# A change to a kernel

A Trainium2 kernel in raw Bass. Each change is traced through the code before it is run; then its result is given, and at the end why.

## The inputs

From the reference program:

~~~python
kernel_name = 'mk_recurrent_d2_jaxref_r8_f7e1cc'
~~~

The reference program's inputs, by name, type and shape:

~~~text
L0_attn_x: float32 [4, 256, 256]
L0_attn_Wq: float32 [256, 256]
L0_attn_Wk: float32 [256, 256]
L0_attn_Wv: float32 [256, 256]
L0_attn_Wo: float32 [256, 256]
L0_ffn_router_weight: float32 [16, 256]
L0_ffn_router_bias: float32 [16]
L0_ffn_gate_up_proj: float32 [16, 256, 512]
L0_ffn_gate_up_proj_bias: float32 [16, 512]
L0_ffn_down_proj: float32 [16, 256, 256]
L0_ffn_down_proj_bias: float32 [16, 256]
L1_attn_Wqk: float32 [256, 256]
L1_attn_bqk: float32 [256]
L1_attn_Wv: float32 [256, 256]
L1_attn_bv: float32 [256]
L1_attn_Wu: float32 [256, 256]
L1_attn_bu: float32 [256]
L1_attn_Wo: float32 [256, 256]
L1_attn_bo: float32 [256]
L1_attn_ln_g: float32 [256]
L1_attn_ln_b: float32 [256]
L1_ffn_router_w: float32 [256, 32]
L1_ffn_w_gate: float32 [32, 256, 96]
L1_ffn_w_up: float32 [32, 256, 96]
L1_ffn_w_down: float32 [32, 96, 256]
L1_ffn_ws_gate: float32 [256, 512]
L1_ffn_ws_up: float32 [256, 512]
L1_ffn_ws_down: float32 [512, 256]
~~~

## The kernel

This version passes the check below. Parts that the changes do not touch are left out, as marked.

~~~python
import concourse.bass as bass
from concourse import mybir
from contextlib import ExitStack
P = 128
D = 256
KD = D // P
TOK = 1024
NTT = TOK // P
TOPK = 4
HEADS, DH = 16, 16
BATCH, SEQ = 4, 256
HALF = 8
MASKED = 1.0e30
E0, F0 = 16, 256
E1, F1 = 32, 96
SH = 512
LIMIT, ALPHA = 7.0, 1.702
EPS = 1e-5
def tiles_needed(experts):
# ... lines 20 to 26 stand in the diff
    p, f = np.arange(P)[:, None], np.arange(P)[None, :]
# ... lines 28 to 34 stand in the diff
    freq = (np.float32(1.0) / np.float32(10000.0) ** (np.arange(half, dtype=np.float32) / np.float32(half))).astype(np.float32)
    for t in range(SEQ // P):
        ang = ((p + t * P).astype(np.float32) * freq[None, :]).astype(np.float32)
        co, si = np.cos(ang), np.sin(ang)
        for w, scale in ((0, -np.float32(DH) ** -0.5), (1, 1.0)):
            at = 2 * DH * t + DH * w
            c[:, C_COS + at:C_COS + at + DH] = np.concatenate([co, co], axis=1) * np.float32(scale)
            c[:, C_SIN + at:C_SIN + at + DH] = np.concatenate([-si, si], axis=1) * np.float32(scale)
    c[:, C_PMOD:C_PMOD + 1] = p % 32
    return c
def build_program(nc, x, consts, wqkv0, wo0, wr0, rb0, gub0, dnb0, gu0, dn0,
                  wqvu1, b768, wo1, lnrow, bo1, wr1, gu1, dn1, wsgu, wsdn, out):
    f32, f32r, bf16, i32, u32 = mybir.dt.float32, mybir.dt.float32r, mybir.dt.bfloat16, mybir.dt.int32, mybir.dt.uint32
    ALU, ACT, AX = mybir.AluOpType, mybir.ActivationFunctionType, mybir.AxisListType
    ctx = ExitStack()
    with ctx:
        def sb(name, shape, dt=f32):
            return ctx.enter_context(nc.sbuf_tensor(name, shape, dt))
# ... lines 53 to 55 left out
        ys_dram = [nc.dram_tensor(f"sorted_rows{n}", (nt * P, D), f32, kind="Internal").ap()
                   for n, nt in ((0, NT0), (1, NT1))]
        cst = sb("cst", [P, C_END])
        ident = cst[:, C_ID:C_ID + P]
        iota = cst[:, C_IOTA:C_IOTA + P]
# ... lines 61 to 68 stand in the diff
        big = sb("experts", [P, E0 * KD * 2 * F0 + E0 * KD * D])
        GU0 = E0 * KD * 2 * F0
        GU1 = E1 * KD * 2 * F1
        gu0_sb, dn0_sb = big[:, 0:GU0], big[:, GU0:]
# ... lines 73 to 90 left out
        xr = sb("xr", [P, NTT, D])
        xn = sb("xn", [P, NTT, D])
        att = sb("att", [P, 8192])
        til = sb("til", [P, 5120])
# ... lines 95 to 101 stand in the diff
        kvb = til[:, 0:512].rearrange("p (s g n) -> p s g n", s=2, g=2)
        xnT1 = att[:, 6144:8192].rearrange("p (k t) -> p k t", k=KD)
        rows1 = att[:, 0:6144].rearrange("p (w t n) -> p w t n", w=3, t=NTT)
        rowsig = xn[:, 0:2, :]
        q1T = xn[:, :, :].rearrange("p t n -> p (t n)").rearrange("p (g t) -> p g t", g=2)
        xg = til[:, 0:1024].rearrange("p (s n) -> p s n", s=4)
        xgT = til[:, 1024:1536].rearrange("p (s k t) -> p s k t", s=2, k=KD)
        gbuf = til[:, 1536:2048].rearrange("p (s n) -> p s n", s=2)
        ubuf = til[:, 2048:2560].rearrange("p (s n) -> p s n", s=2)
        sig = til[:, 2560:3072].rearrange("p (s n) -> p s n", s=2)
# ... lines 112 to 119 stand in the diff
        ftanh = xn[:, 0:2, :]
        fsil = xn[:, 2:4, :]
        shg = big[:, 6144:10240].rearrange("p (h m t) -> p h m t", h=2, m=4)
        shs = til[:, 2048:3072].rearrange("p (s t) -> p s t", s=2)
        a1T = til[:, 3072:3584].rearrange("p (s k t) -> p s k t", s=2, k=KD)
        fbuf = til[:, 3584:4096].rearrange("p (s n) -> p s n", s=2)
        fsig = til[:, 512:1024].rearrange("p (s n) -> p s n", s=2)
# ... lines 127 to 131 left out
        bmat = til[:, 2048:4096].rearrange("p (s k n) -> p s k n", s=4, k=TOPK)
        cg = rou[:, 0:2048].rearrange("p (s k n) -> p s k n", s=2, k=TOPK)
        csum0 = til[:, 4096:4608]
        csum = rou[:, 2048:2560]
        vst = rou[:, 2048:3072].rearrange("p (s t h d) -> p s t h d", s=2, t=2, h=HALF)
        cf = rou[:, 2560:3072].rearrange("p (s n) -> p s n", s=2)
        rtmp = rou[:, 3072:3584].rearrange("p (w h d) -> p w h d", w=2, d=DH)
        gub_f, dnb_f, bsp = til[0:96, 0:512], til[0:96, 512:768], til[0:96, 768:1024].bitcast(bf16)
# ... lines 140 to 165 left out
        wtile = sb("wtile", [P, NT1])
        texcol = sb("texcol", [P, 1])
        nmr = sb("nmr", [P, NTT])
        texi = sb("texi", [P, P], i32)
# ... lines 170 to 176 stand in the diff
        s_x = [sem(f"x_in{h}") for h in range(2)]
        s_cst, s_wr, s_bias, s_wqkv, s_wo0, s_w0, s_w1, s_wqvu1, s_small1, s_tab1 = map(sem, (
            "cst_in", "wr_in", "bias_in", "wqkv_in", "wo_in", "experts0_in", "experts1_in", "wqvu1_in",
            "small1_in", "tables1_in"))
        s_cbf = sem("casts_done")
# ... lines 182 to 185 left out
        class Layer:
            def __init__(self, n):
                self.n, self.E, self.F, self.NT = n, (E0, E1)[n], (F0, F1)[n], (NT0, NT1)[n]
# ... lines 189 to 208 left out
                self.xg_full = [sem(f"gathered{n}_{j}") for j in range(4)]
# ... lines 210 to 221 left out
                self.y_ready = sem(f"weighted_ready{n}")
                self.y_stored = [sem(f"weighted_stored{n}_{j}") for j in range(4)]
                self.icol4 = sem(f"index_rows{n}")
                self.cg_full = [sem(f"four_rows{n}_{j}") for j in range(2)]
                if n == 1:
                    self.cg_read = sem("four_rows_read")
                    self.f_ready = sem("expert_sum_ready")
# ... lines 229 to 239 stand in the diff
        s_nmr = sem("shift_ready")
        s_a1h = sem("a1_normalised")
        s_rst = sem("rope_steps")
        s_bn1, s_a1n, s_rowm, s_qe, s_f1, s_gate1 = map(sem, (
# ... lines 244 to 251 left out
        def run_steps(total, body, stages):
            for u in range(min(lag for lag, _, _ in stages), total + max(lag for lag, _, _ in stages)):
                for lag, every, work in stages:
                    v = u - lag
                    if v % every == 0 and 0 <= v < total:
                        work(v // every, v // every % (body // every))
        def run_tiles(s, stages, rows=()):
            body = 8 if s.n else 4
            def slot4(work):
# ... lines 261 to 268 stand in the diff
        @block.sync
        def _(sp):
            x_rows = x.rearrange("(t p) d -> p t d", p=P)
            for h, t in enumerate((slice(0, 4), slice(4, 8))):
                sp.dma_start(xr[:, t, :], x_rows[:, t, :]).then_inc(s_x[h], 16)
            sp.dma_start(cst[:, :], consts).then_inc(s_cst, 16)
# ... lines 275 to 280 left out
            def load_experts0(c):
                e = slice(c * 4, c * 4 + 4)
# ... lines 283 to 290 left out
            def store_tiles(s):
                rows = ys_dram[s.n].rearrange("(t p) d -> t p d", p=P)
                def store(t, j):
                    sp.wait_ge(s.y_ready, t + 1)
                    sp.dma_start(rows[t], ybuf[:, j, :]).then_inc(s.y_stored[j], 16)
# ... lines 296 to 308 left out
            sp.wait_ge(L[0].y_done, NT0)
# ... lines 310 to 326 left out
        def _(po):
            chain = [0]
            def link(ins):
                chain[0] += 1
                ins.then_inc(s_pool, 1)
# ... lines 332 to 358 left out
            def rotate(i, tt, n):
                ct, st = (cst[:, c + 2 * DH * tt:c + 2 * DH * (tt + 1)].rearrange("p (w d) -> p w d", w=2) for c in (C_COS, C_SIN))
                raw = qk_raw[:, bass.ds(i, 1), :].rearrange("p o (w h d) -> p (o w) h d", w=2, d=DH)
                half = DH // 2
                def wide(a, lo, hi):
                    return a[:, :, lo:hi].unsqueeze(2).broadcast_to([P, 2, HEADS, hi - lo])
                po.tensor_tensor(rtmp[:, :, :, 0:half], raw[:, :, :, half:DH], wide(st, 0, half), ALU.mult).then_inc(s_rst, 1)
                po.tensor_tensor(rtmp[:, :, :, half:DH], raw[:, :, :, 0:half], wide(st, half, DH), ALU.mult).then_inc(s_rst, 1)
                po.wait_ge(s_rst, n * 3 + 2)
                po.tensor_tensor(raw, raw, wide(ct, 0, DH), ALU.mult).then_inc(s_rst, 1)
                po.wait_ge(s_rst, n * 3 + 3)
                po.tensor_tensor(raw, raw, rtmp[:, :, :, :], ALU.add).then_inc(s_rope, 1)
                po.wait_ge(s_rope, n + 1)
            def gather_back(s, i, j):
                po.tensor_copy(idx4[:, j, :], slotu[s.n][:, bass.ds(i * TOPK, TOPK)]).then_inc(s.icol4, 1)
                po.wait_ge(s.icol4, i + 1)
                for k in range(TOPK):
                    po.indirect_dma_start(cg[:, j, k, :], None, ys_dram[s.n],
                                          bass.IndirectOffsetOnAxis(ap=idx4[:, j, k:k + 1], axis=0))\
# ... lines 378 to 385 left out
            for full, part, n in ((gub_f, gub_bf, 2 * F0), (dnb_f, dnb_bf, D)):
                for j in range(3):
                    rows = slice(32 * j, 32 * j + E0)
                    for m in range(j):
                        link(po.tensor_tensor(bsp[rows, 0:n], full[rows, :], ones_e[rows, 0:1].broadcast_to([E0, n]), ALU.mult))
                        link(po.tensor_tensor(full[rows, :], full[rows, :], bsp[rows, 0:n], ALU.subtract))
                    link(po.tensor_tensor(part[rows, :], full[rows, :], ones_e[rows, 0:1].broadcast_to([E0, n]), ALU.mult))
# ... lines 393 to 425 stand in the diff
                po.tensor_copy(idx4[:, j, :], slotu[0][:, bass.ds(b * 2 * TOPK + j * TOPK, TOPK)]).then_inc(L[0].icol4, 1)
                po.wait_ge(L[0].icol4, b * 2 + j + 1)
# ... lines 428 to 443 stand in the diff
            gather_back(L[1], 0, 0)
            for i in range(NTT):
                j = i % 2
                if i + 1 < NTT:
                    gather_back(L[1], i + 1, 1 - j)
                po.wait_ge(L[1].cg_full[j], 64 * (i // 2 + 1))
                po.tensor_tensor(csum.rearrange("p (k n) -> p k n", k=2), cg[:, j, 0:2, :], cg[:, j, 2:4, :], ALU.add)\
                  .then_inc(L[1].cg_read, 1)
                po.wait_ge(L[1].cg_read, i + 1)
                po.tensor_tensor(f1r[:, i, :], csum[:, 0:D], csum[:, D:2 * D], ALU.add).then_inc(s_f1, 1)
                po.wait_ge(s_f1, i + 1)
        @block.scalar
        def _(ac):
            ac.wait_ge(s_dve, 1)
            ac.activation(rstd[:, 0:1], ones_e[:, 0:1], ACT.Sqrt)
            def norm_and_turn(s):
                ac.wait_ge(s.ve_ready, 1)
                ac.activation(sd[:, :], sd[:, :], ACT.Sqrt).then_inc(s.sd_ready, 1)
                for i in range(NTT):
                    ac.wait_ge(s.xT_done, i + 1)
                    ac.activation(s.xnT[:, :, i * P:(i + 1) * P],
                                  ps[:, i % 2, 0:D].rearrange("p (k t) -> p k t", k=KD), ACT.Copy)\
                      .then_inc(s.xnT_ready, 1)
            def top_exp(s):
                ac.wait_ge(s.wexp_in, 1)
                ac.activation(wraw[:, :, :], wraw[:, :, :], ACT.Exp).then_inc(s.wexp_out, 1)
            def tiles(s):
                ac.wait_ge(s.idx_ready, 1)
                def turn(t, j):
# ... lines 473 to 475 left out
                    ac.activation(xgT[:, j % 2, :, :], ps[:, j % 2, 0:D].rearrange("p (k t) -> p k t", k=KD), ACT.Copy)\
                      .then_inc(s.xgT_ready, 1)
                def gate(t, j):
                    if s.n == 0:
                        ac.wait_ge(s.g_ready, t + 1)
                        ac.activation(sig[:, j % 2, 0:s.F], gbuf[:, j % 2, :], ACT.Sigmoid, scale=ALPHA)\
# ... lines 482 to 488 left out
                def weigh(t, j):
# ... lines 490 to 492 left out
                    ac.activation(ybuf[:, j, :], ps[:, 6 + j % 2, 0:D], ACT.Copy, scale=wtile[:, t:t + 1])\
                      .then_inc(s.y_ready, 1)
                def row_sigmoid(i, j):
# ... lines 496 to 498 left out
                    ac.activation(rowsig, rows1[:, 1:3, bass.ds(i, 1), :].rearrange("p w o n -> p (w o) n"), ACT.Sigmoid)\
# ... lines 500 to 504 left out
            def qkv0(i):
                ac.wait_ge(L[0].qkv_done, i + 1)
                b0 = 4 + 2 * (i % 2)
                ac.activation(qk_raw[:, i, :], ps[:, b0, :], ACT.Copy).then_inc(L[0].qkv_read, 1)
                ac.activation(v_rows[:, i, :], ps[:, b0 + 1, 0:D], ACT.Copy).then_inc(L[0].qkv_read, 1)
            qkv0(0)
            top_exp(L[0])
            for i in range(1, NTT):
                qkv0(i)
# ... lines 514 to 549 stand in the diff
                b0 = 4 + 2 * (i % 2)
                ac.activation(att[:, 0:6144].rearrange("p (w t n) -> p w t n", w=3, t=NTT)[:, :, i, :],
                              psf[:, b0 * 512:b0 * 512 + 3 * D].rearrange("p (w n) -> p w n", w=3), ACT.Copy)\
                  .then_inc(L[1].qkv_read, 1)
# ... lines 554 to 559 left out
            for b in range(BATCH):
                ac.activation(qexp[:, 2 * b:2 * b + 2, :], q1r[:, 2 * b:2 * b + 2, :], ACT.Exp).then_inc(s_qe, 1)
# ... lines 562 to 566 left out
            for what, n in MIXED:
                if what == "up":
                    shared(n)
                elif what == "keys":
                    ac.wait_ge(s_qT1, n + 1)
                    ac.activation(q1T[:, :, n * SEQ:(n + 1) * SEQ], ps[:, 4 + n % 2, :].rearrange("p (g t) -> p g t", g=2), ACT.Copy)\
                      .then_inc(s_qT1r, 1)
                else:
                    ac.wait_ge(s_o1, n + 1)
                    ac.activation(a1r[:, 2 * n:2 * n + 2, :], ps[:, 6 + n % 2, :].rearrange("p (t n) -> p t n", t=2), ACT.Copy)\
# ... lines 577 to 581 left out
            for i in range(NTT):
                ac.activation(a1r[:, i, :], a1r[:, i, :], ACT.Identity, bias=nmr[:, i:i + 1], scale=rstd[:, i:i + 1])\
# ... lines 584 to 597 left out
        def _(pe):
            now = [pe.alloc_register(f"expert_now{j}") for j in range(4)]
            before = [pe.alloc_register(f"expert_before{j}") for j in range(4)]
            def turn_and_route(s):
                pe.wait_ge(s_cst, 16)
                pe.wait_ge(s_wr if s.n == 0 else s_small1, 32 if s.n == 0 else 48)
                for i in range(NTT + 1):
                    if i < NTT:
# ... lines 606 to 608 left out
                        for k in range(KD):
                            mm = pe.transpose(ps[:, i % 2, k * P:(k + 1) * P], xn[:, i, k * P:(k + 1) * P], ident)
# ... lines 611 to 617 left out
            def project(s, i):
# ... lines 619 to 626 left out
                for n0, n1 in ((0, 512), (512, 768)):
                    for k in range(KD):
                        mm = pe.matmul(psf[:, b0 * 512 + n0:b0 * 512 + n1], s.xnT[:, k, i * P:(i + 1) * P],
                                       wqkv_sb[:, k, n0:n1], start=(k == 0), stop=(k == KD - 1))
# ... lines 631 to 637 stand in the diff
                for j in range(NTT - 1):
                    n = NTT - 1 - j
                    pe.matmul(out3[:, j + 1:NTT, :], ones_bf[:, :], cnt[:, j, :].unsqueeze(1).broadcast_to([P, n, s.E]),
# ... lines 641 to 644 left out
            def tile_experts(s):
                pe.wait_ge(s.m_ready, 2)
                pe.matmul(ps[:, 3, 384:384 + P], texcol[:, :].broadcast_to([P, P]), ident, start=True, stop=True).then_inc(s.rank_done, 1)
# ... lines 648 to 653 left out
            def tiles(s):
# ... lines 655 to 667 left out
                def turn(t, j):
# ... lines 669 to 671 left out
                    for k in range(KD):
                        mm = pe.transpose(ps[:, j % 2, k * P:(k + 1) * P], xg[:, j, k * P:(k + 1) * P], ident)
                    mm.then_inc(s.xgT_done, 1)
                def up(t, j):
# ... lines 676 to 683 left out
                    for k in range(KD):
                        mm = pe.matmul(ps[:, b0, 0:w], xgT[:, j % 2, k, :], gu[:, bass.ds(e * (KD * w) + k * w, w)],
                                       start=(s.n == 1 and k == 0), stop=(k == KD - 1))
                    mm.then_inc(s.gu_done, 1)
                def turn_h(t, j):
# ... lines 689 to 693 left out
                    for k in range(s.KF):
                        mm = pe.transpose(ps[0:s.FP, 4 + j % 2, k * P:(k + 1) * P], hbuf[:, j % 2, k * s.FP:(k + 1) * s.FP], ident)
                    mm.then_inc(s.hT_done, 1)
                def down(t, j):
                    e = pe.snap((now if j == 0 else before)[j], min_val=0, max_val=s.E - 1)
                    if t >= 2:
                        pe.wait_ge(s.y_ready, t - 1)
                    if s.n == 0:
                        pe.matmul(ps[:, 6 + j % 2, 0:D], selc[:, t:t + 1].broadcast_to([96, P]), dnb_bf[:, :],
                                  start=True, stop=False)
                    pe.wait_ge(s.hT_ready, t + 1)
                    for k in range(s.KF):
                        mm = pe.matmul(ps[:, 6 + j % 2, 0:D], hT[0:s.FP, j % 2, k, :],
                                       dn[0:s.FP, bass.ds(e * (s.KF * D) + k * D, D)],
# ... lines 708 to 717 left out
            for i in range(NTT):
                place(L[0], i)
            for i in range(4, NTT):
# ... lines 721 to 786 stand in the diff
            def project0(tt):
# ... lines 788 to 803 stand in the diff
            project(L[1], 1)
            rank(L[1])
            for i in range(2, 5):
# ... lines 807 to 831 left out
            def keys_values(b):
                if b == 0:
                    pe.wait_ge(L[1].y_ready, NT1)
# ... lines 835 to 839 left out
                for g in range(2):
                    for tt in range(2):
                        mm = pe.transpose(ps[:, 4 + b % 2, g * SEQ + tt * P:g * SEQ + (tt + 1) * P],
# ... lines 843 to 867 left out
            for i in range(NTT + 1):
                if i < NTT:
# ... lines 870 to 873 left out
                    for k in range(KD):
                        mm = pe.transpose(ps[:, 6 + i % 2, k * P:(k + 1) * P], a1r[:, i, k * P:(k + 1) * P], ident)
# ... lines 876 to 887 left out
        def _(ve):
            chain = [0]
            def link(ins):
                chain[0] += 1
                ins.then_inc(s_dve, 1)
                ve.wait_ge(s_dve, chain[0])
            def normalise(s):
                if s.n == 0:
                    for i in range(NTT):
                        if i % 4 == 0:
                            ve.wait_ge(s_x[i // 4], 16)
                        ins = ve.bn_stats(bnst[:, i, :], xr[:, i, :])
                    link(ins)
                for i in range(NTT):
                    ins = ve.bn_aggr(mv[:, i, :], bnst[:, i, :])
                link(ins)
# ... lines 904 to 910 stand in the diff
                for i in range(NTT):
                    ve.tensor_scalar(xn[:, i, :], xr[:, i, :], mv[:, i, 0:1], rstd[:, i:i + 1], ALU.subtract, ALU.mult)\
                      .then_inc(s.xn_ready, 1)
            def route(s):
# ... lines 915 to 922 left out
                if s.n == 0:
                    link(ve.tensor_tensor(lg, out_l, rb0_sb[:, :].unsqueeze(1).broadcast_to([P, NTT, E]), ALU.add))
                else:
                    link(ve.tensor_copy(lg, out_l))
                for i in range(NTT):
                    ins = ve.max(top[:, i, :], lg[:, i, :])
                link(ins)
                ve.tensor_tensor(wraw[:, :, :], top[:, :, 0:TOPK], top[:, :, 0:1].broadcast_to([P, NTT, TOPK]), ALU.subtract)\
                  .then_inc(s.wexp_in, 1)
                for i in range(NTT):
                    ins = ve.max_index(topi[:, i, :], top[:, i, :], lg[:, i, :])
                link(ins)
                link(ve.tensor_copy(topf[:, :, :], topi[:, :, 0:TOPK]))
                oh2 = oh[:, 0:NTT * TOPK * E].rearrange("p (n e) -> p n e", e=E)
                link(ve.tensor_tensor(oh2, iota[:, 0:E].unsqueeze(1).broadcast_to([P, NTT * TOPK, E]),
                                      topf[:, :, :].rearrange("p t k -> p (t k)").unsqueeze(2).broadcast_to([P, NTT * TOPK, E]),
                                      ALU.is_equal))
                with nc.allow_low_precision("zeros and ones: a token's four experts differ"):
                    ve.tensor_reduce(mcnt[:, 0:NTT * E].rearrange("p (t e) -> p t e", e=E), ohv.rearrange("p t k e -> p t e k"),
                                     AX.X, ALU.add).then_inc(s.m_ready, 1)
                ve.wait_ge(s.wexp_out, 1)
                link(ve.tensor_reduce(wsum[:, :], wraw[:, :, :], AX.X, ALU.add))
                link(ve.reciprocal(wsum[:, :], wsum[:, :]))
                link(ve.tensor_tensor(wtop[:, :, :], wraw[:, :, :], wsum[:, :].unsqueeze(2).broadcast_to([P, NTT, TOPK]), ALU.mult))
                ve.wait_ge(s.rank_done, 1)
                link(ve.tensor_scalar(nti[:, 0:E], ps[:, 3, 256:256 + E], float(P - 1), None, ALU.add))
# ... lines 949 to 965 left out
                for i in range(NTT):
# ... lines 967 to 971 left out
                    ve.tensor_tensor(eq4[:, i % 4, :, 0:NT], iota[:, 0:NT].unsqueeze(1).broadcast_to([P, TOPK, NT]),
                                     tqf[:, pick].unsqueeze(2).broadcast_to([P, TOPK, NT]), ALU.is_equal).then_inc(s.eq_ready, 1)
# ... lines 974 to 980 left out
            def tiles(s):
                F = s.F
                def gate(t, j):
                    ve.wait_ge(s.gu_done, t + 1)
                    g, u = ps[:, 2 + j % 2, 0:F], ps[:, 2 + j % 2, F:2 * F]
                    if s.n == 0:
# ... lines 987 to 989 left out
                        ve.scalar_tensor_tensor(out=ubuf[:, j % 2, :], in0=ubuf[:, j % 2, :], scalar=1.0, in1=gbuf[:, j % 2, :],
                                                op0=ALU.add, op1=ALU.mult).then_inc(s.h1_ready, 1)
                        ve.wait_ge(s.h1_ready, t + 1)
                        ve.wait_ge(s.sig_ready, t + 1)
                    else:
                        ve.wait_ge(s.sig_ready, t + 1)
                        ve.tensor_tensor(gbuf[:, j % 2, 0:F], sig[:, j % 2, 0:F], g, ALU.mult).then_inc(s.h1_ready, 1)
# ... lines 997 to 999 left out
                    if s.n == 0:
                        ve.tensor_tensor(hbuf[:, j % 2, :], ubuf[:, j % 2, :], sig[:, j % 2, :], ALU.mult).then_inc(s.h_ready, 1)
                    else:
                        ve.tensor_tensor(hbuf[:, j % 2, 0:F], gbuf[:, j % 2, 0:F], u, ALU.mult).then_inc(s.h_ready, 1)
# ... lines 1004 to 1009 left out
                def row_bias(w):
                    def work(i, j):
                        row = rows1[:, w, bass.ds(i, 1), :].rearrange("p o n -> p (o n)")
                        ve.tensor_tensor(row, row, b768_sb[:, w * D:(w + 1) * D], ALU.add).then_inc(s_z, 1)
                    return work
                def row_silu(i, j):
                    ve.wait_ge(s_e, i + 1)
                    vu = rows1[:, 1:3, bass.ds(i, 1), :].rearrange("p w o n -> p (w o) n")
                    ve.tensor_tensor(vu, vu, rowsig, ALU.mult).then_inc(s_rowm, 1)
                if s.n == 1:
                    ve.wait_ge(s.qkv_read, NTT)
                run_tiles(s, [(2, 1, turned), (1, 1, gate)],
                          [(0, 8, row_bias(0)), (1, 8, row_bias(1)), (2, 8, row_bias(2)), (5, 8, row_silu)])
            link(ve.memset(ones_e[:, :], 1.0))
            ve.memset(ones_bf[:, :], 1.0).then_inc(s_cbf, 1)
# ... lines 1025 to 1039 stand in the diff
                ve.reciprocal(rec[:, :, :], o[:, :, :, DH]).then_inc(s_rec, 1)
                ve.wait_ge(s_rec, n + 1)
                ve.tensor_tensor(ost.rearrange("p t (h d) -> p t h d", d=DH), o[:, :, :, 0:DH],
                                 rec[:, :, :].unsqueeze(3).broadcast_to([P, 2, HALF, DH]), ALU.mult).then_inc(s_on, 1)
            def total(j):
                def work(b, _):
                    ve.wait_ge(L[0].cg_full[j], b * 64 + 64)
                    ve.wait_ge(s_f, b * 2 + j + 2)
                    ve.tensor_tensor(csum0.rearrange("p (k n) -> p k n", k=2), cg[:, j, 0:2, :], cg[:, j, 2:4, :], ALU.add)\
                      .then_inc(s_fp, 1)
                    ve.wait_ge(s_fp, b * 2 + j + 1)
                    ve.tensor_tensor(fsum[:, j, :], csum0[:, 0:D], csum0[:, D:2 * D], ALU.add).then_inc(s_f, 1)
                return work
            def gate0(b, j):
                ve.wait_ge(s_fe, b + 1)
                ve.scalar_tensor_tensor(out=fsil, in0=ftanh, scalar=1.0, in1=fsum, op0=ALU.add, op1=ALU.mult).then_inc(s_sil, 1)
            def residual(b, j):
                ve.wait_ge(s_sil, b + 1)
                ve.wait_ge(s_wo, b + 1)
                ve.scalar_tensor_tensor(out=fsil, in0=fsil, scalar=0.5, in1=ps[:, 7, :].rearrange("p (t n) -> p t n", t=2),
                                        op0=ALU.mult, op1=ALU.mult).then_inc(s_s, 1)
            def add_residual(b, j):
                ve.wait_ge(s_s, b + 1)
                rows = xr[:, bass.ds(b * 2, 2), :]
                ve.tensor_tensor(rows, rows, fsil, ALU.add).then_inc(s_x1, 1)
            def row_stats(b, j):
                ve.wait_ge(s_x1, b + 1)
                for tt in range(2):
# ... lines 1068 to 1076 stand in the diff
            tiles(L[1])
            def elu(b):
                two = slice(2 * b, 2 * b + 2)
                ve.wait_ge(s_qe, b + 1)
                link(ve.tensor_scalar(qexp[:, two, :], qexp[:, two, :], 1.0, -1.0, ALU.min, ALU.add))
                ve.scalar_tensor_tensor(out=q1r[:, two, :], in0=q1r[:, two, :], scalar=0.0, in1=qexp[:, two, :],
                                        op0=ALU.max, op1=ALU.add).then_inc(s_row1, 1)
            def shared(n):
                ve.wait_ge(s_shsig, n + 1)
                link(ve.tensor_tensor(shs[:, n % 2, :], shs[:, n % 2, :], ps[:, n % 2, :], ALU.mult))
                ve.tensor_tensor(shg[:, n // 4, n % 4, :], shs[:, n % 2, :], ps[:, 2 + n % 2, :], ALU.mult).then_inc(s_shr, 1)
            elu(0)
            elu(1)
            for what, n in MIXED:
# ... lines 1091 to 1094 left out
                elif what == "keys":
# ... lines 1096 to 1098 left out
                    ve.tensor_tensor(kvb[:, n % 2, :, :], ps[:, 6 + n % 2, 0:D].rearrange("p (g n) -> p g n", g=2),
                                     bdiag.unsqueeze(1).broadcast_to([P, 2, P]), ALU.mult).then_inc(s_kvr, 1)
                else:
                    ve.wait_ge(s_a1, n + 1)
                    for tt in range(2):
                        ins = ve.bn_stats(bnst[:, 2 * n + tt, :], a1r[:, 2 * n + tt, :])
                    ins.then_inc(s_bn1, 1)
            ve.wait_ge(s_bn1, BATCH)
            for i in range(NTT):
                ins = ve.bn_aggr(mv[:, i, :], bnst[:, i, :])
            link(ins)
            ve.tensor_scalar(sd[:, :], mv[:, :, 1], EPS, None, ALU.add).then_inc(L[1].ve_ready, 1)
            ve.wait_ge(L[1].sd_ready, 2)
            link(ve.reciprocal(rstd[:, :], sd[:, :]))
            ve.scalar_tensor_tensor(out=nmr[:, :], in0=mv[:, :, 0], scalar=-1.0, in1=rstd[:, :], op0=ALU.mult, op1=ALU.mult)\
              .then_inc(s_nmr, 1)
            def mark(ins):
                chain[0] += 1
                ins.then_inc(s_dve, 1)
# ... lines 1118 to 1121 left out
                done["scale", i] = mark(ve.tensor_tensor(a1r[:, i, :], a1r[:, i, :], lng_sb, ALU.mult))
            def affine_shift(i):
                ve.wait_ge(s_dve, done["scale", i])
                done["shift", i] = mark(ve.tensor_tensor(a1r[:, i, :], a1r[:, i, :], lnb_sb[:, :], ALU.add))
            def affine_gate(i):
                ve.wait_ge(s_dve, done["shift", i])
                ve.tensor_tensor(a1r[:, i, :], a1r[:, i, :], u1r[:, i, :], ALU.mult).then_inc(s_a1n, 1)
            def finish_bias(i):
                ve.wait_ge(s_wo1, i + 1)
                ve.tensor_tensor(fbuf[:, i % 2, :], ps[:, i % 2, 0:D], bo1_sb, ALU.add).then_inc(s_s1, 1)
# ... lines 1132 to 1135 left out
            def finish_add(i):
                ve.wait_ge(s_dve, done["gate", i])
                ve.tensor_tensor(xr[:, i, :], xr[:, i, :], fbuf[:, i % 2, :], ALU.add).then_inc(L[1].g_done, 1)
# ... lines 1139 to 1143 left out
            for i in range(NTT + 2):
                if i < NTT:
                    ve.wait_ge(s_sdn, i + 1)
                    ve.wait_ge(s_f1, i + 1)
                    ve.tensor_tensor(f1r[:, i, :], f1r[:, i, :], ps[:, 4 + i % 2, 0:D], ALU.add).then_inc(L[1].f_ready, 1)
                if 1 <= i <= NTT:
                    ve.wait_ge(L[1].fsig_ready, i)
                    ve.tensor_tensor(f1r[:, i - 1, :], f1r[:, i - 1, :], fsig[:, (i - 1) % 2, :], ALU.mult).then_inc(s_gate1, 1)
# ... lines 1152 to 1156 left out
def kernel(**inputs):
# ... lines 1158 to 1161 left out
    def rows(w):
# ... lines 1163 to 1198 left out
~~~

## The check

Each version is built for the chip and then run in the instruction-level simulator with its race detector on. The run must end, and the outputs must be finite and agree with the reference within bounds. A version can fail by a data race, a semaphore race, a deadlock, NaN or inf, wrong values, a read of memory that it has not written, or a refusal by the build. The simulator fills memory that was never written with NaN and refuses most reads of bytes that still belong to an earlier tile.

## Change 1, to the kernel above

~~~diff
--- before.py
+++ after.py
@@ -20,7 +20,7 @@
     return TOK * TOPK // P + experts - 1
 NT0, NT1 = tiles_needed(E0), tiles_needed(E1)
 C_ID, C_IOTA, C_TOK, C_MASK, C_TRI, C_BD, C_COS, C_SIN, C_PMOD, C_END = (
-    0, 128, 256, 264, 392, 520, 648, 712, 776, 777)
+    0, 128, 256, 264, 520, 648, 776, 840, 904, 905)
 def constants():
     import numpy as np
     c = np.zeros((P, C_END), np.float32)
@@ -28,7 +28,7 @@
     c[:, C_ID:C_ID + P] = p == f
     c[:, C_IOTA:C_IOTA + P] = f
     c[:, C_TOK:C_TOK + NTT] = p + P * np.arange(NTT)[None, :]
-    c[:, C_MASK:C_MASK + P] = np.where(f > p, MASKED, 0.0)
+    c[:, C_MASK + P:C_MASK + 2 * P] = np.where(f > p, MASKED, 0.0)
     c[:, C_TRI:C_TRI + P] = p < f
     c[:, C_BD:C_BD + P] = p // DH == f // DH
     half = DH // 2
@@ -61,8 +61,7 @@
         tokid = cst[:, C_TOK:C_TOK + NTT]
         bdiag = cst[:, C_BD:C_BD + P]
         pmod = cst[:, C_PMOD:C_PMOD + 1]
-        ident_bf = sb("ident_bf", [P, P], bf16)
-        mask_bf = sb("mask_bf", [P, P], bf16)
+        maskz = cst[:, C_MASK:C_MASK + 2 * P]
         tri_bf = sb("tri_bf", [P, P], bf16)
         ones_bf = sb("ones_bf", [P, P], bf16)
         ones_e = sb("ones_e", [P, E1])
@@ -95,7 +94,6 @@
         qk_raw = att[:, 0:4096].rearrange("p (t n) -> p t n", t=NTT)
         v_rows = att[:, 4096:6144].rearrange("p (t n) -> p t n", t=NTT)
         xnT0 = att[:, 6144:8192].rearrange("p (k t) -> p k t", k=KD)
-        parts = [a.rearrange("p (t w h n) -> p t w h n", t=2, w=2, h=HALF) for a in (att[:, 6144:8192], til[:, 0:2048])]
         ost = xn[:, 6:7, :].rearrange("p o (t n) -> p (o t) n", t=2)
         q1r, v1r, u1r = (att[:, 2048 * n:2048 * (n + 1)].rearrange("p (t n) -> p t n", t=NTT)
                          for n in range(3))
@@ -112,8 +110,8 @@
         hbuf = til[:, 3072:3584].rearrange("p (s n) -> p s n", s=2)
         hT = til[:, 3584:4096].rearrange("p (s k t) -> p s k t", s=2, k=KD)
         ybuf = til[:, 4096:5120].rearrange("p (s n) -> p s n", s=4)
-        pr = til[:, 2048:2816].rearrange("p (s n) -> p s n", s=2)
-        prT = til[:, 2816:3584].rearrange("p (s n) -> p s n", s=2)
+        pr = [til[:, 384 * n:384 * (n + 1)] for n in range(6)]
+        prT = [til[:, 384 * n:384 * (n + 1)] for n in range(6, 9)] + [att[:, 6144 + 384 * n:6144 + 384 * (n + 1)] for n in range(5)]
         otb = til[:, 3584:4096]
         oTs = xn[:, 4:6, :]
         fsum = til[:, 4608:5120].rearrange("p (t n) -> p t n", t=2)
@@ -170,7 +168,7 @@
         selc = sb("selc", [96, NT0], bf16)
         idx4 = sb("idx4", [P, 2, TOPK], u32)
         stk = sb("stk", [P, 2, 2, SEQ])
-        mxs = sb("mxs", [P, 4, 2])
+        mxs = sb("mxs", [P, 6, 2])
         rec = sb("rec", [P, 2, HALF])
         ps = ctx.enter_context(nc.psum_tensor("ps", [P, 8, 512], f32))
         psf = ps[:, :, :].rearrange("p b n -> p (b n)")
@@ -229,11 +227,11 @@
                     self.fsig_ready = sem("expert_sum_sigmoid")
                     self.g_done = sem("block_rows_ready")
         L = [Layer(0), Layer(1)]
-        (s_rope, s_hl, s_hi, s_vst, s_stkT, s_stk, s_sc, s_mx, s_exp, s_pT, s_pTr, s_pTa, s_pv, s_otr, s_oa, s_rec, s_on,
+        (s_rope, s_vst, s_stkT, s_stk, s_sc, s_mx, s_exp, s_pT, s_pTr, s_pTa, s_pv, s_otr, s_oa, s_rec, s_on,
          s_oT, s_oTr, s_wo, s_s, s_fp, s_f, s_fe, s_sil) = map(sem, (
-            "rope_done", "parts_ready", "high_parts_ready", "v_columns_ready", "stack_turned",
+            "rope_done", "v_columns_ready", "stack_turned",
             "stack_ready", "scores_done", "min_ready", "probs_ready", "probsT_done", "probsT_ready", "probsT_ready_act", "half_attended",
-            "attnT_read", "attn_turned_back", "recip_ready", "attn_ready", "attnT_done", "attnT_ready",
+            "attn_copied", "attn_turned_back", "recip_ready", "attn_ready", "attnT_done", "attnT_ready",
             "wo_done", "s_read", "pair_sums", "expert_sum", "half_tanh", "gated"))
         s_x1 = sem("x1_ready")
         s_x1n = sem("x1_stats")
@@ -261,8 +259,8 @@
                 return lambda t, j: work(t, t % 4)
             tile_stages = [(lag, every, slot4(work)) for lag, every, work in stages]
             run_steps(s.NT, body, tile_stages + (list(rows) if s.n else []))
-        def run_heads(stages):
-            run_steps(BATCH * HEADS, HEADS, stages)
+        def run_pairs(stages):
+            run_steps(BATCH * HEADS // 2, BATCH * HEADS // 2, stages)
         MIXED = (("up", 0), ("up", 1), ("keys", 0), ("up", 2), ("keys", 1), ("queries", 0), ("up", 3), ("keys", 2),
                  ("queries", 1), ("up", 4), ("keys", 3), ("queries", 2), ("up", 5), ("queries", 3))
         block = ctx.enter_context(nc.Block())
@@ -393,33 +391,6 @@
             po.engine_nop().then_inc(s_bsp, 1)
             onehots(L[0])
             gather_tiles(L[0])
-            def one(shape):
-                a = ones_e[:, 0:1]
-                for _ in shape[2:]:
-                    a = a.unsqueeze(1)
-                return a.broadcast_to(shape)
-            def split(b, j):
-                if b >= 1:
-                    po.wait_ge(s_stkT, b * 8 + 4 * j - 4)
-                raw = [qk_raw[:, bass.ds(b * 2 + tt, 1), :].rearrange("p o (w h d) -> p (o w) h d", w=2, d=DH)
-                       [:, :, HALF * j:HALF * (j + 1), :] for tt in range(2)]
-                def places(tt, w, part):
-                    a = parts[j][:, tt, w, :, :]
-                    if w == 0:
-                        return a.rearrange("p h (r c d) -> p h r c d", r=2, c=2)[:, :, :, part, :]
-                    return a.rearrange("p h (c r d) -> p h c r d", r=2, c=2)[:, :, part, :, :]
-                def twice(a):
-                    return a.unsqueeze(2).broadcast_to([P, HALF, 2, DH])
-                for tt in range(2):
-                    for w in range(2):
-                        po.tensor_tensor(places(tt, w, 0).bitcast(f32r), twice(raw[tt][:, w, :, :]), one([P, HALF, 2, DH]), ALU.mult)\
-                          .then_inc(s_hi, 1)
-                po.wait_ge(s_hi, b * 8 + 4 * j + 4)
-                for tt in range(2):
-                    for w in range(2):
-                        ins = po.tensor_tensor(places(tt, w, 1).bitcast(f32r), twice(raw[tt][:, w, :, :]),
-                                               places(tt, w, 0), ALU.subtract)
-                ins.then_inc(s_hl, 1)
             def fetch(b, j):
                 if b >= 1:
                     po.wait_ge(s_f, b * 2 + j + 1)
@@ -428,16 +399,10 @@
                 for k in range(TOPK):
                     po.indirect_dma_start(cg[:, j, k, :], None, ys_dram[0],
                                           bass.IndirectOffsetOnAxis(ap=idx4[:, j, k:k + 1], axis=0)).then_inc(L[0].cg_full[j], 16)
-            split(0, 0)
-            po.wait_ge(L[0].y_ready, NT0)
-            split(0, 1)
             tiles_stored(L[0])
             for b in range(BATCH):
                 fetch(b, 0)
                 fetch(b, 1)
-                if b + 1 < BATCH:
-                    split(b + 1, 0)
-                    split(b + 1, 1)
             onehots(L[1])
             gather_tiles(L[1])
             tiles_stored(L[1])
@@ -514,36 +479,41 @@
             tiles(L[0])
             def stack(n, j):
                 ac.wait_ge(s_stkT, n + 1)
-                ac.activation(stk[:, j % 2, :, :].bitcast(f32r), ps[:, 0, :].rearrange("p (w t) -> p w t", w=2), ACT.Copy)                  .then_inc(s_stk, 1)
-            def probs(h, j):
-                ac.wait_ge(s_mx, h * 2 + 2)
-                if h >= 2:
-                    ac.wait_ge(s_pT, h - 1)
-                for tt, cols in ((0, slice(0, P)), (1, slice(P, 3 * P))):
-                    ins = ac.activation(pr[:, j % 2, cols], ps[:, 1 + j % 2, cols], ACT.Exp,
-                                        bias=mxs[:, j % 4, tt:tt + 1], scale=-1.0)
-                ins.then_inc(s_exp, 1)
+                ac.activation(stk[:, n % 2, :, :], ps[:, 7, :].rearrange("p (w t) -> p w t", w=2), ACT.Copy).then_inc(s_stk, 1)
+            def probs(half):
+                def work(p, j):
+                    h = 2 * p + half
+                    ac.wait_ge(s_mx, h * 2 + 2)
+                    for tt, cols in ((0, slice(0, P)), (1, slice(P, 3 * P))):
+                        ins = ac.activation(pr[h % len(pr)][:, cols], pr[h % len(pr)][:, cols], ACT.Exp,
+                                            bias=mxs[:, h % len(pr), tt:tt + 1], scale=-1.0)
+                    ins.then_inc(s_exp, 1)
+                return work
             def values(half):
                 def work(b, j):
                     if b > 0:
-                        ac.wait_ge(s_pv, b * 2 + half)
+                        ac.wait_ge(s_pv, 4 * b + 2 * half - 2)
                     ac.activation(vst[:, half, :, :, 0:DH], v_rows[:, bass.ds(b * 2, 2), HALF * DH * half:HALF * DH * (half + 1)]
                                   .rearrange("p t (h d) -> p t h d", d=DH), ACT.Copy).then_inc(s_vst, 1)
                 return work
-            def probs_turned_act(n, j):
-                ac.wait_ge(s_pT, n * 4 + 4)
-                ac.activation(prT[:, 1, :], ps[:, 4, 0:3 * P], ACT.Copy).then_inc(s_pTa, 1)
+            def probs_turned_act(p, j):
+                ac.wait_ge(s_pT, 2 * p + 2)
+                if p >= 4:
+                    ac.wait_ge(s_pv, p // 2 - 1)
+                ac.activation(prT[2 * p % 8 + 1], ps[:, 5, 0:3 * P], ACT.Copy).then_inc(s_pTa, 1)
             def attended(n, j):
-                ac.wait_ge(s_pv, n + 2)
-                ac.activation(otb, ps[:, 5 + j, :], ACT.Copy).then_inc(s_otr, 1)
+                ac.wait_ge(s_pv, n + 1)
+                if n >= 2:
+                    ac.wait_ge(s_oa, n // 2)
+                ac.activation(otb[:, n % 2 * SEQ:(n % 2 + 1) * SEQ], ps[:, 6, n % 2 * SEQ:(n % 2 + 1) * SEQ], ACT.Copy).then_inc(s_otr, 1)
             def turned0(n, j):
                 ac.wait_ge(s_oT, n + 1)
-                ac.activation(oTs[:, j, :], ps[:, 7, 0:SEQ], ACT.Copy).then_inc(s_oTr, 1)
+                ac.activation(oTs[:, n % 2, :], ps[:, 7, 0:SEQ], ACT.Copy).then_inc(s_oTr, 1)
             def gate_tanh(b, j):
                 ac.wait_ge(s_f, b * 2 + 4)
                 ac.activation(ftanh, fsum, ACT.Tanh, scale=0.5).then_inc(s_fe, 1)
-            run_heads([(-4, 2, stack), (-4, HEADS, values(0)), (4, HEADS, values(1)), (3, 4, probs_turned_act),
-                           (-2, 1, probs), (HALF, HALF, attended), (12, HALF, turned0), (18, HEADS, gate_tanh)])
+            run_pairs([(0, 8, values(0)), (4, 8, values(1)), (-1, 2, stack), (0, 1, probs(0)), (2, 1, probs_turned_act), (0, 1, probs(1)),
+                       (4, 2, attended), (8, 4, turned0), (10, 8, gate_tanh)])
             norm_and_turn(L[1])
             def qvu1(i):
                 ac.wait_ge(L[1].qkv_done, i + 1)
@@ -631,7 +601,7 @@
                 mm.then_inc(s.qkv_done, 1)
             def rank(s):
                 pe.wait_ge(s.m_ready, 1)
-                pe.wait_ge(s_cbf, 4)
+                pe.wait_ge(s_cbf, 2)
                 cnt = mcnt[:, 0:NTT * s.E].rearrange("p (t e) -> p t e", e=s.E)
                 out3 = ps[:, 3, 0:NTT * s.E].rearrange("p (t e) -> p t e", e=s.E)
                 pe.matmul(out3, tri_bf[:, :], cnt, start=True, stop=False)
@@ -721,66 +691,72 @@
                 project(L[0], i)
             tiles(L[0])
             pe.wait_ge(s_wo0, 16)
-            pe.sem_inc(s_pv, 1)
-            def stack_ready(n, j):
-                pe.wait_ge(s_hl, n + 1)
+            pe.wait_ge(s_rope, NTT)
             def turn_stack(n, j):
+                if n == 0:
+                    pe.wait_ge(L[0].y_ready, NT0 - 1)
                 if n >= 1:
                     pe.wait_ge(s_stk, n)
-                half, h = j // 4, 2 * (j % 4)
-                for tt in range(2):
-                    q, k = (parts[half][:, tt, w, h:h + 2, :].rearrange("p h n -> p (h n)") for w in range(2))
-                    pe.transpose(ps[:, 0, tt * P:(tt + 1) * P], q, ident)
-                    mm = pe.transpose(ps[:, 0, SEQ + tt * P:SEQ + (tt + 1) * P], k, ident)
+                if n >= 5 and n % 2 == 1:
+                    pe.wait_ge(s_oTr, (n - 3) // 2)
+                if n >= 8 and n % 4 == 0:
+                    pe.wait_ge(s_s, n // 4 - 1)
+                for w in range(2):
+                    for tt in range(2):
+                        at = (2 * (n // 4) + tt) * 512 + w * D + (n // 2 % 2) * P + (n % 2) * DH
+                        mm = pe.transpose(ps[:, 7, (2 * w + tt) * P:(2 * w + tt + 1) * P], att[:, at:at + P], ident)
                 mm.then_inc(s_stkT, 1)
-            def stack_in(n, j):
-                pe.wait_ge(s_stk, n + 1)
-            def scores(h, j):
-                if h >= 2:
-                    pe.wait_ge(s_exp, h - 1)
-                bank = ps[:, 1 + j % 2, :]
-                rows = slice(64 * (j % 2), 64 * (j % 2) + 64)
-                q, k = (stk[rows, j // 2 % 2, w, :].bitcast(f32r) for w in range(2))
-                pe.matmul(bank[:, 0:P], q[:, 0:P], k[:, 0:P], start=True, stop=False)
-                pe.matmul(bank[:, 0:P], ident_bf[:, :], mask_bf[:, :], start=False, stop=True)
-                pe.matmul(bank[:, P:3 * P], q[:, P:2 * P], k[:, :], start=True, stop=False)
-                pe.matmul(bank[:, 2 * P:3 * P], ident_bf[:, :], mask_bf[:, :], start=False, stop=True).then_inc(s_sc, 1)
-            def turn_probs(h, j):
-                if h >= BATCH * HEADS - 2:
+            def scores(p, j):
+                n = p // 2
+                if p % 2 == 0:
+                    pe.wait_ge(s_stk, n + 1)
+                if p >= 2:
+                    pe.wait_ge(s_mx, 4 * p - 4)
+                for tt, cols in ((0, slice(0, P)), (1, slice(P, 3 * P))):
+                    for r in (p % 2 * 2, p % 2 * 2 + 1):
+                        rows = slice(32 * r, 32 * r + DH)
+                        mm = pe.matmul(ps[:, r, cols], stk[rows, n % 2, 0, tt * P:(tt + 1) * P],
+                                       stk[rows, n % 2, 1, 0:(tt + 1) * P], start=True, stop=True)
+                        if tt == 1:
+                            mm.then_inc(s_sc, 1)
+            def turn_probs(p, j):
+                for h in (2 * p, 2 * p + 1):
                     pe.wait_ge(s_exp, h + 1)
-                for n in range(3):
-                    mm = pe.transpose(ps[:, 3 + j % 2, n * P:(n + 1) * P], pr[:, j % 2, n * P:(n + 1) * P], ident)
-                mm.then_inc(s_pT, 1)
-            def values_in(n, j):
+                    if p >= 1:
+                        pe.wait_ge((s_pTr, s_pTa)[h % 2], p)
+                    for n in range(3):
+                        mm = pe.transpose(ps[:, 4 + h % 2, n * P:(n + 1) * P], pr[h % len(pr)][:, n * P:(n + 1) * P], ident)
+                    mm.then_inc(s_pT, 1)
+            def attend(n, j):
                 if n == 0:
                     pe.wait_ge(L[0].y_ready, NT0)
-                pe.wait_ge(s_vst, n + 1)
-            def turned_in(r):
-                def work(n, j):
-                    if r < 3:
-                        pe.wait_ge(s_pTr, n * 3 + r + 1)
-                    else:
-                        pe.wait_ge(s_pTa, n + 1)
-                return work
-            def attend(h, j):
-                half, m = j // HALF, j % HALF
-                o = ps[32 * (m % 4):32 * (m % 4) + 32, 5 + half, (m // 4) * SEQ:(m // 4 + 1) * SEQ]
-                pe.matmul(o, vst[:, half, 0, m, :], prT[:, j % 2, 0:SEQ], start=True, stop=False)
-                mm = pe.matmul(o[:, P:SEQ], vst[:, half, 1, m, :], prT[:, j % 2, SEQ:3 * P], start=False, stop=True)
-                if m == HALF - 1:
-                    mm.then_inc(s_pv, 1)
-            def residual_read(b, j):
-                pe.wait_ge(s_s, b + 1)
-            def turn_back(n, j):
-                pe.wait_ge(s_otr, n + 1)
+                if n % 2 == 0:
+                    pe.wait_ge(s_vst, n // 2 + 1)
+                pe.wait_ge(s_pTr, 2 * n + 2)
+                pe.wait_ge(s_pTa, 2 * n + 2)
                 if n >= 1:
-                    pe.wait_ge(s_oTr, n)
+                    pe.wait_ge(s_otr, n)
                 for tt in range(2):
-                    for g in range(2):
-                        mm = pe.transpose(ps[:, 7, tt * SEQ + g * P:tt * SEQ + (g + 1) * P], otb[:, g * SEQ + tt * P:g * SEQ + (tt + 1) * P], ident)
+                    for r in range(4):
+                        o = ps[32 * r:32 * r + 32, 6, n % 2 * SEQ + tt * P:(n % 2 + 1) * SEQ]
+                        src = prT[n % 2 * 4 + r]
+                        mm = pe.matmul(o, vst[:, n // 2 % 2, tt, n % 2 + 2 * r, :], src[:, 0:SEQ] if tt == 0 else src[:, SEQ:3 * P],
+                                       start=(tt == 0), stop=(tt == 1))
+                mm.then_inc(s_pv, 1)
+            def turn_back(m, j):
+                pe.wait_ge(s_otr, 2 * m + 2)
+                pe.wait_ge(s_stk, min(2 * m + 5, 4 * BATCH))
+                if m >= 1:
+                    pe.wait_ge(s_oTr, m)
+                if m >= 2 and m % 2 == 0:
+                    pe.wait_ge(s_s, m // 2)
+                for tt in range(2):
+                    for q in range(2):
+                        rows = ps[:, 7, tt * SEQ:(tt + 1) * SEQ].rearrange("p (r q d) -> p q r d", q=2, d=32)[:, q, :, :]
+                        mm = pe.transpose(rows, otb[:, q * SEQ + tt * P:q * SEQ + (tt + 1) * P], ident)
                 mm.then_inc(s_oa, 1)
-            def turn_rows(n, j):
-                pe.wait_ge(s_on, n + 1)
+            def turn_rows(m, j):
+                pe.wait_ge(s_on, m + 1)
                 for tt in range(2):
                     mm = pe.transpose(ps[:, 7, tt * P:(tt + 1) * P], ost[:, tt, :], ident)
                 mm.then_inc(s_oT, 1)
@@ -788,16 +764,15 @@
                 def work(b, j):
                     if tt == 0:
                         pe.wait_ge(s_oTr, b * 2 + 2)
+                        pe.wait_ge(s_stk, min(4 * b + 8, 4 * BATCH))
                     for k in range(KD):
                         mm = pe.matmul(ps[:, 7, tt * D:(tt + 1) * D], oTs[:, k, tt * P:(tt + 1) * P], wo0_sb[:, k, :],
                                        start=(k == 0), stop=(k == KD - 1))
                     if tt == 1:
                         mm.then_inc(s_wo, 1)
                 return work
-            run_heads([(-4, HALF, stack_ready), (-4, 2, turn_stack), (-2, 2, stack_in), (-2, 1, scores), (0, 1, turn_probs),
-                           (1, HALF, values_in),
-                           (1, 4, turned_in(0)), (2, 4, turned_in(1)), (3, 4, turned_in(2)), (4, 4, turned_in(3)), (1, 1, attend), (26, HEADS, residual_read), (10, HALF, turn_back),
-                           (12, HALF, turn_rows), (22, HEADS, project0(0)), (23, HEADS, project0(1))])
+            run_pairs([(0, 1, scores), (4, 2, attend), (-1, 2, turn_stack), (2, 1, turn_probs),
+                       (7, 4, turn_back), (8, 4, turn_rows), (13, 8, project0(0)), (13, 8, project0(1))])
             pe.wait_ge(s_s, BATCH)
             turn_and_route(L[1])
             project(L[1], 0)
@@ -904,7 +879,7 @@
                 ve.tensor_scalar(sd[:, :], mv[:, :, 1], EPS, None, ALU.add).then_inc(s.ve_ready, 1)
                 if s.n == 0:
                     ve.wait_ge(s_cst, 16)
-                    for dst, c in ((ident_bf, C_ID), (mask_bf, C_MASK), (tri_bf, C_TRI)):
+                    for dst, c in ((tri_bf, C_TRI),):
                         ve.tensor_copy(dst[:, :], cst[:, c:c + P]).then_inc(s_cbf, 1)
                 ve.wait_ge(s.sd_ready, 1)
                 link(ve.reciprocal(rstd[:, :], sd[:, :]))
@@ -1025,15 +1000,20 @@
             normalise(L[0])
             route(L[0])
             tiles(L[0])
-            def smallest(h, j):
-                ve.wait_ge(s_sc, h + 1)
-                for tt, cols in ((0, slice(0, P)), (1, slice(P, 3 * P))):
-                    ve.tensor_reduce(mxs[:, j % 4, tt:tt + 1], ps[:, 1 + j % 2, cols], AX.X, ALU.min).then_inc(s_mx, 1)
-            def probs_turned(r):
-                def work(n, j):
-                    ve.wait_ge(s_pT, n * 4 + r + 1)
-                    ve.tensor_copy(prT[:, r % 2, :], ps[:, 3 + r % 2, 0:3 * P]).then_inc(s_pTr, 1)
-                return work
+            def smallest(p, j):
+                for h in (2 * p, 2 * p + 1):
+                    ve.wait_ge(s_sc, h + 1)
+                    if h >= len(pr):
+                        ve.wait_ge(s_pT, h - len(pr) + 1)
+                    for tt, cols in ((0, slice(0, P)), (1, slice(P, 3 * P))):
+                        ve.tensor_tensor_reduce(out=pr[h % len(pr)][:, cols], in0=ps[:, h % 4, cols], in1=maskz[:, (1 - tt) * P:2 * P],
+                                                scale=1.0, scalar=3.0e38, op0=ALU.add, op1=ALU.min,
+                                                accum_out=mxs[:, h % len(pr), tt:tt + 1]).then_inc(s_mx, 1)
+            def probs_turned(p, j):
+                ve.wait_ge(s_pT, 2 * p + 1)
+                if p >= 4:
+                    ve.wait_ge(s_pv, p // 2 - 1)
+                ve.tensor_copy(prT[2 * p % 8], ps[:, 4, 0:3 * P]).then_inc(s_pTr, 1)
             def scale_rows(n, j):
                 ve.wait_ge(s_oa, n + 1)
                 o = ps[:, 7, :].rearrange("p (t h d) -> p t h d", t=2, d=32)
@@ -1068,9 +1048,8 @@
                     ve.bn_stats(bnst[:, bass.ds(b * 2 + tt, 1), :].rearrange("p o n -> p (o n)"),
                                 xr[:, bass.ds(b * 2 + tt, 1), :].rearrange("p o n -> p (o n)")).then_inc(s_x1n, 1)
             ve.sem_inc(s_f, 2)
-            run_heads([(-2, 1, smallest), (0, 4, probs_turned(0)), (1, 4, probs_turned(1)), (2, 4, probs_turned(2)),
-                           (12, HEADS, total(0)), (16, HEADS, total(1)), (10, HALF, scale_rows), (21, HEADS, gate0),
-                           (23, HEADS, residual), (24, HEADS, add_residual), (25, HEADS, row_stats)])
+            run_pairs([(0, 1, smallest), (2, 1, probs_turned), (7, 4, scale_rows), (6, 8, total(0)), (8, 8, total(1)),
+                       (11, 8, gate0), (13, 8, residual), (14, 8, add_residual), (14, 8, row_stats)])
             ve.wait_ge(s_x1n, NTT)
             normalise(L[1])
             route(L[1])
~~~

### Trace

**Step 1. Hunks in order.**
- `C_*`: the mask area widens to 264:520 and later offsets move by 128. The mask is written at 392:520. `ident_bf` and `mask_bf` go; `maskz` is a view.
- `parts` goes. `pr` becomes six 384-wide slots in til 0:2304. `prT` becomes eight slots, in til 2304:3456 and att 6144:8064.
- `mxs` gets 6 slots. `s_hl` and `s_hi` go. `run_heads` becomes `run_pairs`, total 32.
- Pool: `split` goes with its waits on `s_stkT`, `s_hi` and `y_ready`.
- ACT: stack from bank 7, in-place exp, odd transposes from bank 5, `otb` halves from bank 6.
- PE: `s_cbf` wait 2; new turn_stack, scores (banks 0-3), turn_probs (4, 5), attend (6), turn_back/turn_rows/project0 (7).
- DVE: one cast; `smallest` uses `tensor_tensor_reduce`; new lags.

**Step 2. Constants and space.** Zeros are at 264:392, mask at 392:520, then TRI 520, BD 648, COS 776, SIN 840 (64 each), PMOD 904, END 905; nothing overlaps. `maskz[:, (1 - tt) * P:2 * P]` is 128 wide for tt=0 (mask) and 256 for tt=1 (zeros, mask), matching `cols`. Space: −512 B, +512 B, +16 B per partition. Growth is small.

**Step 3. `s_cbf`.** The visible increments are the memset of `ones_bf` (1) and one cast (1), so 2 meets `pe.wait_ge(s_cbf, 2)`. Any other user of the removed names would lie in left-out lines.

**Step 4. Does turn_stack pick the right heads?** For n=3, w=1, tt=0: at = 0+256+128+16 = 400, read to 528. Rows 32r to 32r+15 are heads 9, 11, 13, 15; the gap rows are unused, and 512:528 is the next token tile. For n=15, tt=1 the read is 3984:4112, touching `v_rows`. That was written by ACT's `qkv0` long before the `s_stk` values PE has waited for. Rotation is covered by `pe.wait_ge(s_rope, NTT)`. No unwritten bytes are read.

**Step 5. Bank 7, by hand.** PE order: u=-1 stack 0, u=1, 3, 5 stacks 1-3, u=7 stack 4 then turn_back 0, u=8 turn_rows 0, u=9 stack 5, u=11 stack 6 then turn_back 1, u=12 turn_rows 1, u=13 stack 7 then project b=0, u=15 stack 8 then turn_back 2.
- Stack 0 waits `NT0 - 1` = 46. NT0 = 47, t=46 is in bank 6 and t=45 in bank 7, so bank 7 is free.
- turn_back 0 waits `s_stk` 5, which covers stack 4. turn_rows waits `s_on`, after DVE's reads. Stack 5 waits `s_oTr` (5-3)//2 = 1.
- project 0 waits `s_oTr` 2 and `s_stk` 8. Stack 8 waits `s_s` 1.
- Middle: stack 9 (u=17) follows turn_rows 2 and waits 3; stack 12 follows project 1 and waits `s_s` 2.
- Last: turn_back 6 (u=31) follows project 2 (u=29) and waits `s_s` 3; `min(..., 16)` caps the stack counts.
Every user is preceded by the previous reader.

**Step 6. Banks 0-3 and row tiles.** The PSUM page of the Trainium skill says TensorE writes from different row tiles must not meet in one bank. Here row tile r writes only `ps[:, r, cols]`. For reuse, p=2 waits `s_mx` 4, which is pair 0 at four increments per pair; p=31 waits 120, pairs 0-29. ACT no longer reads these banks. `start=True` on the second column range clears bits, not the finished first range.

**Step 7. `smallest`.** in0 is PSUM, in1 is SBUF, output and accumulator are fp32 SBUF: one PSUM input, legal. The min with seed 3.0e38 over score+mask gives the row minimum; `ACT.Exp` with scale −1 and that bias gives at most 1, masked entries 0. Slot reuse: h=6 waits `s_pT` 1, after PE read slot 0; PE had waited `s_exp`, so `mxs` slot 0 is read too.

**Step 8. First writes over layer 0's buffers.** `pr` covers xg, xgT, gbuf and part of ubuf. DVE waits `s_sc` 1, and PE issues scores after all its tiles; the TensorE page states that matmuls complete in program order. gbuf's ACT reads were awaited through `sig_ready`. `prT[1]` by ACT lies on sig, read by DVE before the `s_mx` chain. `prT[3..7]` lie on xnT0, whose PE reads precede.

**Step 9. Probabilities and attend.** Bank 4 is read by DVE at `s_pT` 2p+1, bank 5 by ACT at 2p+2; PE waits counts p before rewriting. prT: p=4 writes slots 0/1 after `s_pv` 1, and attend 0 was their reader; p=31 waits 14, attend 13, heads 52-55, and slots 6/7 held heads 54/55. attend n reads `prT[n % 2 * 4 + r]`, which is h%8. In bank 6 each r has its own quadrant: tt=0 starts 256 columns, tt=1 adds onto 128:256 with key tile 1. `s_otr` n precedes the next write into the bank. `values`: b=1 half 0 waits `s_pv` 2 (stacks 0, 1), half 1 waits 4.

**Step 10. Order of heads after turning back.** Stack parity q and row group r hold head 2r+q. `(r q d)` writes columns at 64r+32q, exactly head 2r+q in `scale_rows`. The output is a [128, 4, 32] fp32 view; steps are in the free dimensions, and the narrow-transpose pairing rule does not concern fp32. Whether the builder takes a three-dimensional output for a transpose, the Trainium skill does not say; matmul takes one in `out3`. A small doubt remains.

**Step 11. Can the engines block each other?** PE u=4: attend 0 needs `s_pTr` and `s_pTa` 2, given by DVE and ACT at u=3, which need turn_probs 1 at PE u=3. PE u=6: attend 1 precedes turn_probs 4 and needs pair 3, copied at u=5. PE u=7: turn_back 0 needs attended 1 (ACT u=6) and stack 4 (first in ACT u=7 among the waits PE must feed). turn_rows 0 at u=8 needs DVE scale_rows 0 at u=7, whose earlier work PE has already issued. PE u=13: project needs turned0 1 (ACT u=12) and stack 7. PE u=15 needs `s_s` 1, from DVE u=13, whose gate0 needs gate_tanh (ACT u=10) and totals (u=6, 8). Pool fetch needs only `s_f`, and total b raises it in step. At the end project 3 falls at u=37 and row_stats at 38, inside ranges to 44 and 45. No cycle appears.

**Step 12. Hand-over to layer 1.** `pe.wait_ge(s_s, BATCH)` covers DVE's reads of banks 0-4 and 7; earlier waits cover 5 and 6. xnT1 over `prT` is written after `xT_done`, later than every attend. The removed Pool wait on `y_ready` guarded `parts`; `tiles_stored` (body left out) precedes the fetches.

**Step 13. Weighing.** No fault was found. The riskiest new access is bank 7 shared by four PE jobs, closed by `pe.wait_ge(s_stk, min(2 * m + 5, 4 * BATCH))` and the `s_oTr`/`s_s` waits. What remains is builder acceptance of the strided transpose and of `tensor_tensor_reduce`. The forecast is a pass.

Verdict before the run: it passes the check (chance of passing: 81 in 100).

### Result

The version passed the check. It also gave the right result on a Trainium2 chip.

## Why change 1 passed

A near version failed with a data race:

~~~text
PsumBankConflict: PSUM bank conflict (core 0): DVE READ(ps) and the earlier PE WRITE(ps) both use PSUM bank 0, partitions 0-31, and nothing orders them: the earlier instruction is PE instruction #596 and engine DVE is only synchronized with PE instructions through #590.
Prior Instruction I-5262 :  PE Matmult wait:S[stack_ready]>=1 out=[dt.float32@ps_set+384:[[4096, 128], [1, 128]]] in=[dt.float32@cst_set:[[905, 128], [1, 128]], dt.float32@att_set+16:[[8192, 128], [1, 128]]] start_tensor_calc=True stop_tensor_calc=True is_transpose=True tile_size=(128, 128) tile_position=(0, 0) 
[cut]
~~~

From that version to this one (the hunks that bear on the fault; 4 others are left out):

~~~diff
--- before.py
+++ after.py
@@ -480,6 +480,5 @@
             def stack(n, j):
                 ac.wait_ge(s_stkT, n + 1)
-                ac.activation(stk[:, n % 2, :, :].rearrange("p w (t n) -> p (w t) n", t=2), ps[:, 0:4, 3 * P:4 * P], ACT.Copy)\
-                  .then_inc(s_stk, 1)
+                ac.activation(stk[:, n % 2, :, :], ps[:, 7, :].rearrange("p (w t) -> p w t", w=2), ACT.Copy).then_inc(s_stk, 1)
             def probs(half):
                 def work(p, j):
@@ -695,10 +694,16 @@
             pe.wait_ge(s_rope, NTT)
             def turn_stack(n, j):
+                if n == 0:
+                    pe.wait_ge(L[0].y_ready, NT0 - 1)
                 if n >= 1:
                     pe.wait_ge(s_stk, n)
+                if n >= 5 and n % 2 == 1:
+                    pe.wait_ge(s_oTr, (n - 3) // 2)
+                if n >= 8 and n % 4 == 0:
+                    pe.wait_ge(s_s, n // 4 - 1)
                 for w in range(2):
                     for tt in range(2):
                         at = (2 * (n // 4) + tt) * 512 + w * D + (n // 2 % 2) * P + (n % 2) * DH
-                        mm = pe.transpose(ps[:, 2 * w + tt, 3 * P:4 * P], att[:, at:at + P], ident)
+                        mm = pe.transpose(ps[:, 7, (2 * w + tt) * P:(2 * w + tt + 1) * P], att[:, at:at + P], ident)
                 mm.then_inc(s_stkT, 1)
             def scores(p, j):
@@ -741,4 +746,5 @@
             def turn_back(m, j):
                 pe.wait_ge(s_otr, 2 * m + 2)
+                pe.wait_ge(s_stk, min(2 * m + 5, 4 * BATCH))
                 if m >= 1:
                     pe.wait_ge(s_oTr, m)
@@ -759,4 +765,5 @@
                     if tt == 0:
                         pe.wait_ge(s_oTr, b * 2 + 2)
+                        pe.wait_ge(s_stk, min(4 * b + 8, 4 * BATCH))
                     for k in range(KD):
                         mm = pe.matmul(ps[:, 7, tt * D:(tt + 1) * D], oTs[:, k, tt * P:(tt + 1) * P], wo0_sb[:, k, :],
~~~

Bank 7 carries four PE jobs: stack turning, turning back, turning rows and the output projection. It holds because each writer waits for the previous reader. `turn_stack` waits `s_stk` n, `s_oTr` for odd n from 5 and `s_s` for every fourth n from 8; `turn_back` and `project0` wait on `s_stk`.

The near version wrote the turned stacks into the spare columns of the score banks: `ps[:, 2 * w + tt, 3 * P:4 * P]`. The message's writer has `ps_set+384`, `att_set+16` and `stack_ready` 1. That is n=1, w=0, tt=0, bank 0.

The reader is likely `smallest` for h=0. `scores(1)` uses banks 2 and 3, and the bank 0 read for h=4 waits for scores issued after that transpose. For h=0, DVE waits only `s_sc` 1, and PE issues `turn_stack(1)` at u=1 with no wait on `s_mx`.

Columns 0:384 and 384:512 are disjoint, but the rule goes by bank and quadrant. The PSUM page states that rule, and the message reports a breach of it. Moving the stacks to `ps[:, 7, ...]` leaves banks 0 to 3 to `scores` and `smallest`, ordered by `s_sc` and by `pe.wait_ge(s_mx, 4 * p - 4)`. No chip run of the near version is shown.

The trace in hindsight. The forecast was right. Steps 5 and 6 decided it: the bank 7 order with its waits, and score banks that only PE writes and DVE reads. Step 11 has one false statement, "Pool fetch needs only `s_f`"; the printed `fetch` also waits on `L[0].icol4`, which Pool's own copy raises, so no cycle follows. The recounted semaphore values and stage numbers agree with the code. Step 10's doubt about the three-dimensional transpose output, and step 13's about `tensor_tensor_reduce`, are settled for these forms by the pass and the chip run. Steps 3 and 12 leaned in part on left-out lines: other users of the removed names and the body of `tiles_stored`.

To carry over. When a change puts new matmul or transpose output into spare columns of a PSUM bank, check every other engine's access to that bank and quadrant for an ordering wait. When it moves the output into a shared bank instead, list the bank's users in issue order and name the wait on each previous reader.
